# A change to a kernel

A Trainium2 kernel in raw Bass. Each change is traced through the code before it is run; then its result is given, and at the end why.

## The inputs

From the reference program:

~~~python
kernel_name = 'mk_conv_attn_hybrid_d4_conv_nchw256_880e36'
~~~

The reference program's inputs, by name, type and shape:

~~~text
x: float32 [2, 256, 48, 48]
L0_conv_ln_g: float32 [256]
L0_conv_ln_b: float32 [256]
L0_conv_pos_scale: float32 [1]
L0_conv_in_proj_w: float32 [1024, 256]
L0_conv_out_proj_w: float32 [256, 512]
L0_conv_conv_w_f: float32 [512, 4]
L0_conv_conv_b_f: float32 [512]
L0_conv_xproj_w_f: float32 [48, 512]
L0_conv_dtproj_w_f: float32 [512, 16]
L0_conv_dtproj_b_f: float32 [512]
L0_conv_A_log_f: float32 [512, 16]
L0_conv_D_f: float32 [512]
L0_conv_conv_w_b: float32 [512, 4]
L0_conv_conv_b_b: float32 [512]
L0_conv_xproj_w_b: float32 [48, 512]
L0_conv_dtproj_w_b: float32 [512, 16]
L0_conv_dtproj_b_b: float32 [512]
L0_conv_A_log_b: float32 [512, 16]
L0_conv_D_b: float32 [512]
L1_conv_Wqkv: float32 [256, 768]
L1_conv_bqkv: float32 [768]
L1_conv_dw_w: float32 [256, 1, 3, 3]
L1_conv_dw_b: float32 [256]
L1_conv_Wproj: float32 [256, 256]
L1_conv_bproj: float32 [256]
L1_conv_bn1_g: float32 [256]
L1_conv_bn1_b: float32 [256]
L1_conv_bn1_m: float32 [256]
L1_conv_bn1_v: float32 [256]
L1_conv_alpha1: float32 [1]
L1_conv_Wfc1: float32 [256, 2048]
L1_conv_bfc1: float32 [2048]
L1_conv_Wfc2: float32 [2048, 256]
L1_conv_bfc2: float32 [256]
L1_conv_bn2_g: float32 [256]
L1_conv_bn2_b: float32 [256]
L1_conv_bn2_m: float32 [256]
L1_conv_bn2_v: float32 [256]
L1_conv_alpha2: float32 [1]
L2_attn_W_embed: float32 [3, 768, 256]
L2_attn_b_embed: float32 [3, 768]
L2_attn_W_out: float32 [256, 768]
L2_attn_b_out: float32 [256]
L2_ffn_W_gat: float32 [256, 16]
L2_ffn_att_src: float32 [4, 4]
L2_ffn_att_dst: float32 [4, 4]
L2_ffn_b_gat: float32 [16]
L2_ffn_ln_gamma: float32 [16]
L2_ffn_ln_beta: float32 [16]
L2_ffn_W1: float32 [4, 256, 512]
L2_ffn_b1: float32 [4, 512]
L2_ffn_W2: float32 [4, 512, 256]
L2_ffn_b2: float32 [4, 256]
L2_ffn_edge_index: int32 [2, 1048576]
L3_attn_q_weight: float32 [256, 256]
L3_ffn_gate_w: float32 [256, 8]
L3_ffn_gate_b: float32 [8]
L3_ffn_w1: float32 [8, 256, 1024]
L3_ffn_b1: float32 [8, 1024]
L3_ffn_w2: float32 [8, 1024, 256]
L3_ffn_b2: float32 [8, 256]
~~~

## The kernel

This version passes the check below. Parts that the changes do not touch are left out, as marked.

~~~python
import concourse.bass as bass
from concourse import mybir
from contextlib import ExitStack
import numpy as np
F32 = mybir.dt.float32
I32 = mybir.dt.int32
I16 = mybir.dt.int16
BF16 = mybir.dt.bfloat16
ALU = mybir.AluOpType
ACT = mybir.ActivationFunctionType
AX = mybir.AxisListType
P = 128
NB = 2
C = 256
KC = C // P
HW = 48
L = HW * HW
M = NB * L
T = 384
NT = L // T
BANK = 512
DI = 512
JD = DI // P
DS = 16
DR = 16
TAP = 4
HALO = TAP - 1
PR = DR + 1 + 2 * DS
MT = 461
MC = -(-L // MT)
NCH = 2 * NB * MC
STEPS = DS * JD
PAIR = STEPS // 2
def sems(nc, ctx, *names):
    return [ctx.enter_context(nc.semaphore(n)) for n in names]
def fresh(nc, used):
    with nc.Block() as block:
        @block.sync
        def _(sp):
            for s in used:
                sp.sem_clear(s)
class Core:
    pass
def load_constants(nc, ctx, k, A):
    with ExitStack() as own:
        (loaded,) = sems(nc, own, "loaded")
        with nc.Block() as block:
            @block.sync
            def _(sp):
                n = 0
                for b in range(NB):
                    sp.dma_start(k.X[:, :, b * L:(b + 1) * L],
                                 A["x"][b].rearrange("(k p) n -> p k n", p=P)).then_inc(loaded, 16)
                    n += 16
                for dst, name in ((k.ident, "c_ident"), (k.mean_w, "c_mean"), (k.group_w, "c_group")):
                    sp.dma_start(dst[:], A[name]).then_inc(loaded, 16)
# ... lines 57 to 62 stand in the diff
    N = k.N if N is None else N
    with ExitStack() as ctx:
        xs = ctx.enter_context(nc.sbuf_tensor(k.name("xs"), [P, DEEP, T], F32))
        sq = ctx.enter_context(nc.sbuf_tensor(k.name("sq"), [P, DEEP, KC, T], F32))
        rstd = ctx.enter_context(nc.sbuf_tensor(k.name("rstd"), [P, DEEP, TT], F32))
        used = sems(nc, ctx, "x_summed", "mean_ready", "centered", "squared", "sq_summed", "var_ready", "rooted",
                    "inverted", "spread", "normalized")
        x_summed, mean_ready, centered, squared, sq_summed, var_ready, rooted, inverted, spread, normalized = used
        with nc.Block() as block:
            @block.gpsimd
            def _(pool):
                for s in range(NT + 2):
                    if s < NT:
                        if s >= DEEP:
                            pool.wait_ge(mean_ready, s - DEEP + 1)
                        at = bass.ds(b * L + s * T, T)
                        pool.tensor_tensor(xs[:, s % DEEP, :], k.X[:, 0, at], k.X[:, 1, at], ALU.add).then_inc(x_summed, 1)
                    if s >= 2:
                        v = s - 2
                        pool.wait_ge(squared, v + 1)
                        pool.tensor_tensor(sq[:, v % DEEP, 0, :], sq[:, v % DEEP, 0, :], sq[:, v % DEEP, 1, :], ALU.add)\
                            .then_inc(sq_summed, 1)
            @block.tensor
            def _(pe):
                for s in range(NT + 2):
                    if s < NT:
                        pe.wait_ge(x_summed, s + 1)
                        if s >= DEEP:
# ... lines 91 to 96 stand in the diff
                        if v >= DEEP:
                            pe.wait_ge(normalized, v - DEEP + 1)
                        for t in range(TT):
# ... lines 100 to 105 stand in the diff
                        for t in range(TT):
                            mm = pe.matmul(k.PS[:, DEEP + v % DEEP, P + t * P:2 * P + t * P],
                                           rstd[:, v % DEEP, t:t + 1].broadcast_to([P, P]), k.ident[:],
                                           start=True, stop=True)
                        mm.then_inc(spread, 1)
            @block.vector
            def _(dve):
                for s in range(NT + 2):
                    if s < NT:
                        dve.wait_ge(mean_ready, s + 1)
                        mean = k.PS[:, s % DEEP, :T].rearrange("p (o t) -> p o t", o=1).broadcast_to([P, KC, T])
                        dve.tensor_tensor(N[:, :, s * T:(s + 1) * T], k.X[:, :, bass.ds(b * L + s * T, T)],
                                          mean, ALU.subtract).then_inc(centered, 1)
                    if 1 <= s <= NT:
                        v = s - 1
                        dve.wait_ge(rooted, v + 1)
                        dve.reciprocal(rstd[:, v % DEEP, :], rstd[:, v % DEEP, :]).then_inc(inverted, 1)
                    if s >= 2:
                        v = s - 2
                        dve.wait_ge(spread, v + 1)
                        root = k.PS[:, DEEP + v % DEEP, P:P + T].rearrange("p (o t) -> p o t", o=1)\
                                .broadcast_to([P, KC, T])
                        n = N[:, :, v * T:(v + 1) * T]
                        dve.tensor_tensor(n, n, root, ALU.mult).then_inc(normalized, 1)
            @block.scalar
            def _(act):
                for s in range(NT + 1):
                    if s < NT:
                        act.wait_ge(centered, s + 1)
                        if s >= DEEP:
                            act.wait_ge(var_ready, s - DEEP + 1)
                        act.activation(sq[:, s % DEEP, :, :], N[:, :, s * T:(s + 1) * T], ACT.Square)\
                           .then_inc(squared, 1)
                    if s >= 1:
                        v = s - 1
                        act.wait_ge(var_ready, v + 1)
                        if v >= DEEP:
                            act.wait_ge(spread, v - DEEP + 1)
                        act.activation(rstd[:, v % DEEP, :], k.PS[:, DEEP + v % DEEP, 0:TT], ACT.Sqrt, bias=eps[:])\
                           .then_inc(rooted, 1)
        fresh(nc, used)
def chunk(g):
    b, r = divmod(g, 2 * MC)
    rev, i = divmod(r, MC)
    return b, rev, MC - 1 - i if rev else i
def tokens(g):
    b, _, c = chunk(g)
    at = c * MT
    return b, at, min(MT, L - at)
def wide(g):
    return tokens(g)[2]
def is_fwd(g):
    return g < NCH and not chunk(g)[1]
def is_rev(g):
    return 0 <= g < NCH and chunk(g)[1] == 1
def fwd_before(g):
    return sum(is_fwd(x) for x in range(g))
def rev_before(g):
    return sum(is_rev(x) for x in range(g))
def step_at(S):
    g, s = divmod(S, STEPS)
    p, r = divmod(s, PAIR)
    return g, p, r // 2, 2 * p + r % 2
def mamba(nc, k, A):
    with ExitStack() as ctx:
        def sb(name, shape, dt=F32):
            return ctx.enter_context(nc.sbuf_tensor(k.name(name), shape, dt))
        w = Core()
        w.w_in = sb("w_in", [P, KC, 2 * DI])
        w.w_out = sb("w_out", [P, JD, C])
        w.w_x = sb("w_x", [P, 2, JD, PR])
        w.w_dt = sb("w_dt", [DR + 1, 2, DI])
# ... lines 178 to 187 left out
def mamba_input(nc, k, A, w):
    with ExitStack() as ctx:
# ... lines 190 to 212 left out
        with nc.Block() as block:
# ... lines 214 to 234 left out
            def _(pool):
                pool.memset(w.pad[:], 0.0).then_inc(padded, 1)
                pool.wait_ge(params, 160)
                for d in range(2):
                    for j in range(JD):
                        pool.tensor_scalar(w.ddiag[:, d, j, :], k.ident[:], w.vec[:, d, j, 1:2], None, ALU.mult)
# ... lines 241 to 247 left out
def mamba_chunks(nc, ctx, k, A, w):
    def sb(name, shape, dt=F32):
        return ctx.enter_context(nc.sbuf_tensor(k.name(name), shape, dt))
# ... lines 251 to 269 left out
    PS = k.PS
# ... lines 271 to 299 left out
    with nc.Block() as block:
# ... lines 301 to 394 left out
        def _(pe):
# ... lines 396 to 464 left out
            def out(g, m, half):
                if half == 0:
# ... lines 467 to 474 left out
                    pe.matmul(PS[:, m, :wide(g)], k.ident[:], XR[:, m, :wide(g)], start=True, stop=False)
# ... lines 476 to 480 left out
            def first(g, p):
# ... lines 482 to 498 left out
                for j in range(2 * p, 2 * p + 2):
                    pe.matmul(PS[:, j, :wide(g)], w.ddiag[:, rev, j, :], XS[:, g % 2, j, :wide(g)], start=True, stop=False)
                    if rev:
                        pe.matmul(PS[:, j, :wide(g)], k.ident[:], YF[:, j, :wide(g)], start=False, stop=False)
# ... lines 503 to 511 left out
            for S in range(STEPS * NCH):
# ... lines 513 to 515 left out
                pe.matmul(PS[:, j, :wide(g)], k.ident[:], G[:, S % 4, :wide(g)], start=False, stop=(n == DS - 1))\
# ... lines 517 to 952 left out
def linear_attention_block(nc, k, A, b):
    with ExitStack() as ctx:
        def sb(name, shape, dt=F32):
            return ctx.enter_context(nc.sbuf_tensor(k.name(name), shape, dt))
# ... lines 957 to 959 left out
        TT = sb("TT", [P, KC, L])
# ... lines 961 to 967 left out
        with ExitStack() as own:
            def sbo(name, shape, dt=F32):
                return own.enter_context(nc.sbuf_tensor(k.name(name), shape, dt))
# ... lines 971 to 985 left out
            with nc.Block() as block:
                @block.sync
                def _(sp):
                    n = 0
                    for dst, name in ((vec, "l1_vec"), (w_qkv, "l1_w_qkv"), (w_pr, "l1_w_proj"), (dw, "l1_dw"),
                                      (hmask, "c_head")):
                        sp.dma_start(dst[:], A[name]).then_inc(l1_loaded, 16)
                        n += 16
                    for dst, src in ((bkv[:], A["l1_bkv"].broadcast_to([P, 2 * C])),
                                     (alpha[:], A["l1_alpha"].broadcast_to([P, 2]))):
                        sp.dma_start(dst, src).then_inc(l1_loaded, 16)
                        n += 16
                    assert n == 112
                    for dst, name in ((w1, "l1_w_fc1"), (w2, "l1_w_fc2"), (b1, "l1_b_fc1")):
                        sp.dma_start(dst[:], A[name]).then_inc(fc_loaded, 16)
# ... lines 1001 to 1049 left out
                def _(pool):
                    pool.memset(IMG[:], 0.0)
                    pool.wait_ge(l1_loaded, 112)
                    for t in range(TAPS * TAPS):
                        pool.tensor_scalar(dwd[:, t, :], k.ident[:], dw[:, 1, t:t + 1], None, ALU.mult)
# ... lines 1055 to 1062 left out
            with nc.Block() as block:
# ... lines 1064 to 1123 left out
                def _(act):
# ... lines 1125 to 1148 left out
                    for n in range(NQ + 1):
                        if n < NQ:
                            c, m = n // KC, n % KC
                            act.wait_ge(tt_raw, n + 1)
                            tt = TT[:, m, c * T:(c + 1) * T]
                            act.activation(tt, tt, ACT.Identity, bias=SB[:, m, 0, 1:2], scale=SB[:, m, 0, 0:1])\
                               .then_inc(tt_done, 1)
                        if n >= 1:
                            c, m = (n - 1) // KC, (n - 1) % KC
                            act.wait_ge(tt_done, n)
                            act.activation(FF[:, m, c * T:(c + 1) * T], TT[:, m, c * T:(c + 1) * T], ACT.Identity,
# ... lines 1160 to 1162 left out
                def _(dve):
# ... lines 1164 to 1185 left out
                    for n in range(NQ):
                        c, m = n // KC, n % KC
                        dve.wait_ge(pr_ready, n + 1)
                        dve.scalar_tensor_tensor(TT[:, m, c * T:(c + 1) * T], k.PS[:, n % 4, :T],
# ... lines 1190 to 1203 left out
        two_layer(nc, ctx, k, lambda i, c: TT[:, i, bass.ds(c * T, T)], lambda i, m: w1[:, i, m * P:(m + 1) * P], lambda m: b1[:, m:m + 1],
# ... lines 1205 to 1209 left out
S = L // 3
ST = S // P
S2 = S // 2
def softmax_attention(nc, k, A, b):
    norm_image(nc, k, b, k.eps5)
    with ExitStack() as ctx:
        def sb(name, shape, dt=F32):
            return ctx.enter_context(nc.sbuf_tensor(k.name(name), shape, dt))
# ... lines 1218 to 1231 left out
        with nc.Block() as block:
# ... lines 1233 to 1238 left out
            def _(pe):
                for t in range(ST):
                    if t >= 2:
                        pe.wait_ge(xv_done, t - 1)
                    for i in range(KC):
                        mm = pe.transpose(k.PS[:, t % 2, i * P:(i + 1) * P], k.N[:, i, 2 * S + t * P:2 * S + (t + 1) * P],
                                          k.ident[:])
# ... lines 1246 to 1256 left out
        with nc.Fori(0, NH) as h:
            with nc.Block() as block:
# ... lines 1259 to 1264 left out
                def _(pe):
# ... lines 1266 to 1286 left out
                    for t in range(ST + 1):
# ... lines 1288 to 1296 left out
                        if t >= 1:
                            v = t - 1
                            pe.wait_ge(p_done, v + 1)
                            for g in range(2):
                                if v >= 1:
                                    pe.wait_ge(pt_done, 2 * (v - 1) + g + 1)
                                for a in range(3):
                                    kt = 3 * g + a
                                    mm = pe.transpose(k.PS[:, 4 + g, a * P:(a + 1) * P], PR[:, v % 2, kt * P:(kt + 1) * P],
                                                      k.ident[:])
# ... lines 1307 to 1408 left out
class EdgeLists:
    def __init__(self, nc, ctx, k, edges, h):
        def sb(name, shape, dt=I32):
            return ctx.enter_context(nc.sbuf_tensor(k.name(name), shape, dt))
# ... lines 1413 to 1417 left out
    def move(self, sp):
        for dst, w in ((self.V, 0), (self.DSTS, 1)):
            src = self.edges[w].rearrange("(p c) -> p c", p=P)[:, bass.ds(self.h * EH, EH)]
            sp.dma_start(dst[:], src).then_inc(self.edges_in, 16)
# ... lines 1422 to 1440 left out
def split_block(nc, k, blk, held, g):
    with ExitStack() as ctx:
        def sb(name, shape, dt=I32):
            return ctx.enter_context(nc.sbuf_tensor(k.name(name), shape, dt))
# ... lines 1445 to 1465 left out
        with nc.Block() as block:
# ... lines 1467 to 1522 left out
            def _(pe):
                with pe.If(held > 0):
                    pe.wait_ge(count_done, 1)
                    pe.matmul(k.PS[0:1, 1, 0:P], lim[:, NU:NU + 1], k.ident[:], start=True, stop=True).then_inc(count_row, 1)
        fresh(nc, used)
def split_edges(nc, k, A, g):
    with ExitStack() as own:
# ... lines 1530 to 1534 left out
        with nc.Block() as block:
            @block.sync
            def _(sp):
                sp.dma_start(g.iota_b[:], A["c_iota"].broadcast_to([P, BW])).then_inc(g.iota_in, 16)
                for dst, name in ((g.w1, "l2_w1"), (g.w2, "l2_w2"), (g.b1, "l2_b1"), (g.b2, "l2_b2")):
                    sp.dma_start(dst[:], A[name]).then_inc(g.w_loaded, 16)
            @block.tensor
            def _(pe):
                for h in range(NU):
                    mm = pe.matmul(k.PS[0:1, 0, h * P:(h + 1) * P], k.cnt[:, h:h + 1], k.ident[:], start=True, stop=True)
# ... lines 1545 to 1565 left out
def graph_features(nc, k, A, g):
    DEEP = 3
    TT = T // P
    NG = NB * NT
    with ExitStack() as ctx:
        def sb(name, shape, dt=F32):
            return ctx.enter_context(nc.sbuf_tensor(k.name(name), shape, dt))
        xs = sb("xs", [P, DEEP, T])
        sq = sb("sq", [P, DEEP, KC, T])
        rstd = sb("rstd", [P, DEEP, TT])
# ... lines 1576 to 1585 left out
        used = sems(nc, ctx, "x_summed", "mean_ready", "centered", "squared", "sq_summed", "var_ready", "rooted",
                    "inverted", "spread", "normalized", "h_ready", "h_scaled", "gs_done", "block_in", "last_done",
                    "count_done", "count_row", "lists_done", "lists_out")
        (x_summed, mean_ready, centered, squared, sq_summed, var_ready, rooted,
         inverted, spread, normalized, h_ready, h_scaled, gs_done, block_in, last_done,
         count_done, count_row, lists_done, lists_out) = used
        with nc.Block() as block:
            @block.gpsimd
            def _(pool):
                for s in range(NG + 2):
# ... lines 1596 to 1600 left out
                    if s >= 2:
                        v = s - 2
                        pool.wait_ge(squared, v + 1)
                        pool.tensor_tensor(sq[:, v % DEEP, 0, :], sq[:, v % DEEP, 0, :], sq[:, v % DEEP, 1, :], ALU.add)\
                            .then_inc(sq_summed, 1)
            @block.tensor
            def _(pe):
                for s in range(NG + 3):
                    if s < NG:
# ... lines 1610 to 1612 left out
                        pe.matmul(k.PS[:, s % DEEP, :T], k.mean_w[:], xs[:, s % DEEP, :], start=True, stop=True)\
                          .then_inc(mean_ready, 1)
                    if 1 <= s <= NG:
                        v = s - 1
                        pe.wait_ge(sq_summed, v + 1)
                        if v >= DEEP:
                            pe.wait_ge(normalized, v - DEEP + 1)
                        for t in range(TT):
                            mm = pe.matmul(k.PS[:, DEEP + v % DEEP, t:t + 1], sq[:, v % DEEP, 0, t * P:(t + 1) * P],
                                           k.mean_w[:, 0:1], start=True, stop=True)
                        mm.then_inc(var_ready, 1)
                    if 2 <= s <= NG + 1:
                        v = s - 2
                        pe.wait_ge(inverted, v + 1)
                        for t in range(TT):
                            mm = pe.matmul(k.PS[:, DEEP + v % DEEP, P + t * P:2 * P + t * P],
                                           rstd[:, v % DEEP, t:t + 1].broadcast_to([P, P]), k.ident[:],
                                           start=True, stop=True)
                        mm.then_inc(spread, 1)
                    if s >= 3:
# ... lines 1633 to 1635 left out
                        for t in range(TT):
                            at = v * T + t * P
                            for i in range(KC):
                                mm = pe.matmul(k.PS[:, 6 + b, (c * TT + t) * HE:(c * TT + t + 1) * HE],
# ... lines 1640 to 1644 left out
                pe.matmul(k.PS[0:1, 0, 0:P], lim[:, NU:NU + 1], k.ident[:], start=True, stop=True).then_inc(count_row, 1)
            @block.scalar
            def _(act):
                for s in range(NG + 1):
# ... lines 1649 to 1654 left out
                    if s >= 1:
# ... lines 1656 to 1659 left out
                        act.activation(rstd[:, v % DEEP, :], k.PS[:, DEEP + v % DEEP, 0:TT], ACT.Sqrt, bias=k.eps5[:])\
# ... lines 1661 to 1679 left out
            def _(dve):
# ... lines 1681 to 1734 left out
                def heads(b):
# ... lines 1736 to 1745 left out
                    for w in range(2):
                        dst = (g.GS if w == 0 else g.GD)[:, at, 0:E2]
                        dve.tensor_reduce(dst, tmp[:, w, :, :].rearrange("p t (h e) -> p t h e", e=E2), AX.X, ALU.add)\
# ... lines 1749 to 1776 left out
def graph_mixture(nc, k, A):
    with ExitStack() as top:
        g = Core()
        def keep(name, shape, dt=F32):
            return top.enter_context(nc.sbuf_tensor(k.name(name), shape, dt))
# ... lines 1782 to 1791 left out
        with ExitStack() as own:
            def sbo(name, shape, dt=F32):
                return own.enter_context(nc.sbuf_tensor(k.name(name), shape, dt))
# ... lines 1795 to 1816 left out
def graph_tables(nc, k, g):
    with ExitStack() as ctx:
        def sb(name, shape, dt=F32):
            return ctx.enter_context(nc.sbuf_tensor(k.name(name), shape, dt))
# ... lines 1821 to 1874 left out
def block_sums(nc, k, g, blk, longest, held):
    with ExitStack() as ctx:
        def sb(name, shape, dt=F32):
            return ctx.enter_context(nc.sbuf_tensor(k.name(name), shape, dt))
# ... lines 1879 to 2063 left out
def gates(nc, k, g):
    with ExitStack() as ctx:
        def sb(name, shape, dt=F32):
            return ctx.enter_context(nc.sbuf_tensor(k.name(name), shape, dt))
# ... lines 2068 to 2083 left out
        with nc.Block() as block:
# ... lines 2085 to 2182 left out
            def _(pe):
                pe.wait_ge(ge_done, 1)
                for n in range(2):
                    mm = pe.transpose(k.PS[0:2 * TM, n, 0:P], GE[:, 2 * n:2 * n + 2, :].rearrange("p e t -> p (e t)"),
                                      k.ident[:])
# ... lines 2188 to 2197 left out
def gated_experts(nc, k, A, g):
    with ExitStack() as ctx:
        def sb(name, shape, dt=F32):
            return ctx.enter_context(nc.sbuf_tensor(k.name(name), shape, dt))
# ... lines 2202 to 2296 left out
def transposed_image(nc, k, dst):
    with ExitStack() as own:
        used = sems(nc, own, "t_ready", "t_done")
        t_ready, t_done = used
        with nc.Block() as block:
            @block.tensor
            def _(pe):
                for t in range(LT):
                    if t >= 4:
                        pe.wait_ge(t_done, t - 3)
                    for i in range(KC):
                        mm = pe.transpose(k.PS[:, t % 4, i * P:(i + 1) * P], k.N[:, i, t * P:(t + 1) * P], k.ident[:])
                    mm.then_inc(t_ready, 1)
            @block.vector
            def _(dve):
                for t in range(LT):
                    dve.wait_ge(t_ready, t + 1)
                    dve.tensor_copy(dst[:, t, :], k.PS[:, t % 4, 0:C]).then_inc(t_done, 1)
        fresh(nc, used)
def sigmoid_attention(nc, k, A, b):
    with ExitStack() as ctx:
        def sb(name, shape, dt=F32):
            return ctx.enter_context(nc.sbuf_tensor(k.name(name), shape, dt))
# ... lines 2320 to 2347 left out
                                    pe.wait_ge(val_used, c + 1)
                                    pe.sem_inc(k.turns, 1)
                                for o in range(KC):
                                    mm = pe.matmul(k.PS[:, 4 + 2 * u + o, :T], XT[:, m, o * P:(o + 1) * P],
                                                   AT[:, m % NA, :], start=(m == 0), stop=(m == LT - 1))
                                mm.then_inc(att_used if m < FREE else val_ready, 1)
            @block.scalar
            def _(act):
                act.sem_inc(att_done, NA)
                act.sem_inc(att_used, FREE)
                act.sem_inc(val_ready, 1)
                with act.Fori(0, NT // 2) as i:
                    for u in range(2):
                        c = i * 2 + u
                        for m in range(LT):
                            act.wait_ge(sc_ready, c * LT + m + 1)
                            act.sem_inc(k.turns, 1)
                            if m == NA - 1:
                                act.wait_ge(val_ready, c + 1)
                            elif m < NA:
                                act.wait_ge(att_used, c * FREE + LT - NA + m + 1)
                            else:
                                act.wait_ge(att_used, c * FREE + FREE + m - NA + 1)
                            act.sem_inc(k.turns, 1)
                            act.activation(AT[:, m % NA, :], k.PS[:, m % NA, :T], ACT.Sigmoid).then_inc(att_done, 1)
            @block.vector
            def _(dve):
                dve.sem_inc(val_used, 2)
                with dve.Fori(0, NT // 2) as i:
                    for u in range(2):
                        c = i * 2 + u
                        dve.wait_ge(val_ready, c + 2)
                        dve.sem_inc(k.turns, 1)
                        x = k.X[:, :, bass.ds(b * L + c * T, T)]
                        dve.tensor_tensor(x, x, k.PS[:, 4 + 2 * u:4 + 2 * u + KC, :T], ALU.add).then_inc(val_used, 1)
        fresh(nc, used)
def sigmoid_input(nc, k, A, b, w_q, QT, XT):
    DEEP = 3
    TT = T // P
    with ExitStack() as ctx:
        def sb(name, shape, dt=F32):
            return ctx.enter_context(nc.sbuf_tensor(k.name(name), shape, dt))
        xs = sb("xs", [P, DEEP, T])
        sq = sb("sq", [P, DEEP, KC, T])
        rstd = sb("rstd", [P, DEEP, TT])
        used = sems(nc, ctx, "w_in", "x_summed", "mean_ready", "centered", "squared", "sq_summed", "var_ready", "rooted",
                    "inverted", "spread", "normalized", "t_ready", "t_done", "q_ready", "q_done")
        (w_in, x_summed, mean_ready, centered, squared, sq_summed, var_ready, rooted,
         inverted, spread, normalized, t_ready, t_done, q_ready, q_done) = used
        with nc.Block() as block:
            @block.sync
            def _(sp):
                sp.dma_start(w_q[:], A["l3_w_q"]).then_inc(w_in, 16)
            @block.gpsimd
            def _(pool):
                for s in range(NT + 2):
                    if s < NT:
                        if s >= DEEP:
                            pool.wait_ge(mean_ready, s - DEEP + 1)
                        at = bass.ds(b * L + s * T, T)
                        pool.tensor_tensor(xs[:, s % DEEP, :], k.X[:, 0, at], k.X[:, 1, at], ALU.add).then_inc(x_summed, 1)
                    if s >= 2:
                        v = s - 2
                        pool.wait_ge(squared, v + 1)
                        pool.tensor_tensor(sq[:, v % DEEP, 0, :], sq[:, v % DEEP, 0, :], sq[:, v % DEEP, 1, :], ALU.add)\
                            .then_inc(sq_summed, 1)
            @block.tensor
            def _(pe):
                for s in range(NT + 3):
                    if s < NT:
                        pe.wait_ge(x_summed, s + 1)
                        if s >= 2:
# ... lines 2420 to 2425 stand in the diff
                        if v >= 2:
                            pe.wait_ge(normalized, v - 1)
                        for t in range(TT):
                            mm = pe.matmul(k.PS[:, 2 + v % 2, t:t + 1], sq[:, v % DEEP, 0, t * P:(t + 1) * P],
                                           k.mean_w[:, 0:1], start=True, stop=True)
                        mm.then_inc(var_ready, 1)
                    if s >= 3:
                        v = s - 3
                        pe.wait_ge(normalized, v + 1)
                        if v == 0:
                            pe.wait_ge(w_in, 16)
                        for m in range(KC):
                            if v:
                                pe.wait_ge(q_done, KC * (v - 1) + m + 1)
                            for i in range(KC):
# ... lines 2441 to 2446 stand in the diff
                        for t in range(TT):
                            mm = pe.matmul(k.PS[:, 2 + v % 2, P + t * P:2 * P + t * P],
                                           rstd[:, v % DEEP, t:t + 1].broadcast_to([P, P]), k.ident[:],
                                           start=True, stop=True)
                        mm.then_inc(spread, 1)
                    if s >= 3:
                        for t in range(TT * (s - 3), TT * (s - 2)):
                            if t >= 2:
                                pe.wait_ge(t_done, t - 1)
                            for i in range(KC):
                                mm = pe.transpose(k.PS[:, 4 + t % 2, i * P:(i + 1) * P], k.N[:, i, t * P:(t + 1) * P],
                                                  k.ident[:])
                            mm.then_inc(t_ready, 1)
            @block.scalar
            def _(act):
                for s in range(NT + 3):
                    if s < NT:
                        act.wait_ge(centered, s + 1)
                        if s >= DEEP:
                            act.wait_ge(var_ready, s - DEEP + 1)
                        act.activation(sq[:, s % DEEP, :, :], k.N[:, :, s * T:(s + 1) * T], ACT.Square)\
                           .then_inc(squared, 1)
                    if 1 <= s <= NT:
                        v = s - 1
                        act.wait_ge(var_ready, v + 1)
                        if v >= DEEP:
                            act.wait_ge(spread, v - DEEP + 1)
                        act.activation(rstd[:, v % DEEP, :], k.PS[:, 2 + v % 2, 0:TT], ACT.Sqrt, bias=k.eps5[:])\
                           .then_inc(rooted, 1)
                    if s >= 3:
                        v = s - 3
                        for m in range(KC):
                            act.wait_ge(q_ready, KC * v + m + 1)
                            act.activation(QT[:, m, v * T:(v + 1) * T], k.PS[:, 6 + m, :T], ACT.Copy).then_inc(q_done, 1)
            @block.vector
            def _(dve):
                for s in range(NT + 3):
                    if s < NT:
                        dve.wait_ge(mean_ready, s + 1)
                        mean = k.PS[:, s % 2, :T].rearrange("p (o t) -> p o t", o=1).broadcast_to([P, KC, T])
                        dve.tensor_tensor(k.N[:, :, s * T:(s + 1) * T], k.X[:, :, bass.ds(b * L + s * T, T)],
                                          mean, ALU.subtract).then_inc(centered, 1)
                    if 1 <= s <= NT:
                        v = s - 1
                        dve.wait_ge(rooted, v + 1)
                        dve.reciprocal(rstd[:, v % DEEP, :], rstd[:, v % DEEP, :]).then_inc(inverted, 1)
                    if 2 <= s <= NT + 1:
                        v = s - 2
                        dve.wait_ge(spread, v + 1)
                        root = k.PS[:, 2 + v % 2, P:P + T].rearrange("p (o t) -> p o t", o=1).broadcast_to([P, KC, T])
                        n = k.N[:, :, v * T:(v + 1) * T]
                        dve.tensor_tensor(n, n, root, ALU.mult).then_inc(normalized, 1)
                    if s >= 3:
                        for t in range(TT * (s - 3), TT * (s - 2)):
                            dve.wait_ge(t_ready, t + 1)
                            dve.tensor_copy(XT[:, t, :], k.PS[:, 4 + t % 2, 0:C]).then_inc(t_done, 1)
        fresh(nc, used)
NE = 8
F = 4 * C
FBE = F // P
CAP = (5 * M // 4 + NE - 1) // NE
RT = 120
NR = CAP // RT
CH = CAP // 2
END = float(NE * CAP + 1)
NO_SLOT = 8192.0
ZN = 9
ZW = NE * CAP * C // (P * ZN)
def route_images(nc, k, A, st):
    DEEP = 3
    TT = T // P
    NV = NB * NT
    QV = 3
    QT_ = QV * TT
    NQ = NV // QV
    with ExitStack() as ctx:
        def sb(name, shape, dt=F32):
            return ctx.enter_context(nc.sbuf_tensor(k.name(name), shape, dt))
        xs = sb("xs", [P, DEEP, T])
        sq = sb("sq", [P, DEEP, KC, T])
        rstd = sb("rstd", [P, DEEP, TT])
        XT = sb("XT5", [P, TM, C])
        LG = sb("LG", [P, QT_, NE])
        OH = sb("OH", [P, QT_, NE])
        POS = sb("POS", [P, QT_, NE])
        red = sb("red", [P, 6, QT_])
        SI = sb("SI", [P, TM], I32)
        PF = sb("PF", [P, QT_ + 1, NE])
        tri = sb("tri", [P, P])
        ones = sb("ones", [P, P])
        key = sb("key", [P, NE])
        gate_w = sb("gate_w", [P, KC, NE])
        gate_b = sb("gate_b", [P, NE])
        used = sems(nc, ctx, "x_summed", "mean_ready", "centered", "squared", "sq_summed", "var_ready", "rooted",
                    "inverted", "spread", "normalized", "t_ready", "t_done", "gate_in", "lg_ready", "lg_shifted", "lg_exp",
                    "oh_done", "count_ready", "slot_done")
        (x_summed, mean_ready, centered, squared, sq_summed, var_ready, rooted,
         inverted, spread, normalized, t_ready, t_done, gate_in, lg_ready, lg_shifted, lg_exp,
         oh_done, count_ready, slot_done) = used
        def ring(v):
            return slice(v % NT * T, (v % NT + 1) * T)
        def each(ap):
            return ap.rearrange("p (t o) -> p t o", o=1).broadcast_to([P, QT_, NE])
        def every(ap):
            return ap.rearrange("p (o e) -> p o e", o=1).broadcast_to([P, QT_, NE])
        with nc.Block() as block:
            @block.sync
            def _(sp):
                sp.dma_start(gate_w[:], A["l3_gate_w"]).then_inc(gate_in, 16)
                sp.dma_start(tri[:], A["c_tri"]).then_inc(gate_in, 16)
                sp.dma_start(gate_b[:], A["l3_gate_b"].broadcast_to([P, NE])).then_inc(gate_in, 16)
                sp.dma_start(key[:], A["c_key"].broadcast_to([P, NE])).then_inc(gate_in, 16)
                for e in range(2):
                    load_expert(sp, A, st, e)
            @block.gpsimd
            def _(pool):
                def scatter(t):
                    if t % QT_ == 0:
                        pool.wait_ge(slot_done, t // QT_ + 1)
                        pool.wait_ge(t_done, t + QT_)
                        if t == 0:
                            pool.wait_ge(k.buf_clear, 16 * ZN)
                    pool.indirect_dma_start(
                        out=k.buf_dram, out_offset=bass.IndirectOffsetOnAxis(ap=SI[:, t:t + 1], axis=0),
                        in_=XT[:, t, :], in_offset=None, bounds_check=NE * CAP - 1, oob_is_err=False)\
                        .then_inc(k.row_sent, 16)
                for s in range(NV + 2):
                    if s < NV:
                        if s >= DEEP:
                            pool.wait_ge(mean_ready, s - DEEP + 1)
                        pool.tensor_tensor(xs[:, s % DEEP, :], k.X[:, 0, s * T:(s + 1) * T], k.X[:, 1, s * T:(s + 1) * T],
                                           ALU.add).then_inc(x_summed, 1)
                    if s >= 2:
                        v = s - 2
                        pool.wait_ge(squared, v + 1)
                        pool.tensor_tensor(sq[:, v % DEEP, 0, :], sq[:, v % DEEP, 0, :], sq[:, v % DEEP, 1, :], ALU.add)\
                            .then_inc(sq_summed, 1)
                    if s >= 2 * QV + 3:
                        for t in range(TT):
                            scatter(TT * (s - 2 * QV - 3) + t)
                for t in range(TT * (NV + 2 - 2 * QV - 3), TM):
                    scatter(t)
                pool.wait_ge(k.row_sent, 16 * TM)
            @block.tensor
            def _(pe):
                def count(q):
                    oh = OH[:].rearrange("p t e -> p (t e)")
                    pe.wait_ge(oh_done, q + 1)
                    pe.matmul(k.PS[:, 6 + q % 2, P:P + QT_ * NE], tri[:], oh, start=True, stop=True)
                    pe.matmul(k.PS[:, 6 + q % 2, 2 * P:2 * P + QT_ * NE], ones[:], oh, start=True, stop=True)\
                      .then_inc(count_ready, 1)
                for s in range(NV + 3):
                    if s < NV:
                        pe.wait_ge(x_summed, s + 1)
                        if s >= 2:
# ... lines 2602 to 2607 stand in the diff
                        if v >= 2:
                            pe.wait_ge(normalized, v - 1)
                        for t in range(TT):
                            mm = pe.matmul(k.PS[:, 2 + v % 2, t:t + 1], sq[:, v % DEEP, 0, t * P:(t + 1) * P],
                                           k.mean_w[:, 0:1], start=True, stop=True)
                        mm.then_inc(var_ready, 1)
                    if s >= 3:
                        v = s - 3
                        q, r = divmod(v, QV)
                        pe.wait_ge(normalized, v + 1)
                        if v == 0:
                            pe.wait_ge(gate_in, 64)
                        if r == 0 and q >= 2:
                            pe.wait_ge(slot_done, q - 1)
                        for t in range(TT):
                            n, at = TT * v + t, (v % NT) * T + t * P
                            if n >= 2:
                                pe.wait_ge(t_done, n - 1)
                            for i in range(KC):
                                mm = pe.transpose(k.PS[:, 4 + n % 2, i * P:(i + 1) * P], k.N[:, i, at:at + P], k.ident[:])
                            mm.then_inc(t_ready, 1)
                        for t in range(TT):
                            at, lg = (v % NT) * T + t * P, (r * TT + t) * NE
                            for i in range(KC):
# ... lines 2632 to 2637 stand in the diff
                        for t in range(TT):
                            mm = pe.matmul(k.PS[:, 2 + v % 2, P + t * P:2 * P + t * P],
                                           rstd[:, v % DEEP, t:t + 1].broadcast_to([P, P]), k.ident[:],
                                           start=True, stop=True)
# ... lines 2642 to 2647 stand in the diff
                def exp(q):
                    act.wait_ge(lg_shifted, q + 1)
                    act.activation(LG[:], LG[:], ACT.Exp).then_inc(lg_exp, 1)
                for s in range(NV + 3):
                    if s < NV:
                        act.wait_ge(centered, s + 1)
                        if s >= DEEP:
                            act.wait_ge(var_ready, s - DEEP + 1)
                        act.activation(sq[:, s % DEEP, :, :], k.N[:, :, ring(s)], ACT.Square).then_inc(squared, 1)
                    if 1 <= s <= NV:
                        v = s - 1
                        act.wait_ge(var_ready, v + 1)
                        if v >= DEEP:
                            act.wait_ge(spread, v - DEEP + 1)
                        act.activation(rstd[:, v % DEEP, :], k.PS[:, 2 + v % 2, 0:TT], ACT.Sqrt, bias=k.eps5[:])\
                           .then_inc(rooted, 1)
                    if s >= 3:
                        for n in range(TT * (s - 3), TT * (s - 2)):
                            act.wait_ge(t_ready, n + 1)
                            act.activation(XT[:, n, :], k.PS[:, 4 + n % 2, 0:C], ACT.Copy).then_inc(t_done, 1)
                    if s >= 2 * QV and s % QV == 0:
                        exp(s // QV - 2)
                exp(NQ - 1)
            @block.vector
            def _(dve):
                mx, total, prb, pos, base, kept = (red[:, i, :] for i in range(6))
                def shift(q):
                    dve.wait_ge(lg_ready, QV * (q + 1))
                    logits = k.PS[:, 6 + q % 2, 0:QT_ * NE].rearrange("p (t e) -> p t e", e=NE)
                    dve.tensor_tensor(LG[:], logits, every(gate_b[:]), ALU.add)
                    dve.drain()
                    dve.tensor_reduce(mx, LG[:], AX.X, ALU.max)
                    dve.drain()
                    dve.tensor_tensor(LG[:], LG[:], each(mx), ALU.subtract).then_inc(lg_shifted, 1)
                def choose(q):
                    dve.wait_ge(lg_exp, q + 1)
                    dve.tensor_reduce(total, LG[:], AX.X, ALU.add)
                    dve.drain()
                    dve.reciprocal(total, total)
                    dve.drain()
                    dve.tensor_tensor(LG[:], LG[:], each(total), ALU.mult)
                    dve.drain()
                    dve.tensor_reduce(prb, LG[:], AX.X, ALU.max)
                    dve.drain()
                    dve.tensor_tensor(OH[:], LG[:], each(prb), ALU.is_equal)
                    dve.drain()
                    dve.tensor_tensor(POS[:], OH[:], every(key[:]), ALU.mult)
                    dve.drain()
                    dve.tensor_reduce(base, POS[:], AX.X, ALU.max)
                    dve.drain()
                    dve.tensor_tensor(OH[:], POS[:], each(base), ALU.is_equal).then_inc(oh_done, 1)
                    dve.drain()
                    dve.tensor_scalar(base, base, -1.0, END, ALU.mult, ALU.add)
                def place(q):
                    at = slice(q * QT_, (q + 1) * QT_)
                    dve.wait_ge(count_ready, q + 1)
                    tot = k.PS[:, 6 + q % 2, 2 * P:2 * P + QT_ * NE].rearrange("p (t e) -> p t e", e=NE)
                    for e in range(NE):
                        dve.tensor_tensor_scan(PF[:, 1:QT_ + 1, e], tot[:, :, e], OH[:, :, e], PF[:, 0, e:e + 1],
                                               ALU.add, ALU.max)
                    dve.drain()
                    dve.tensor_tensor(POS[:], k.PS[:, 6 + q % 2, P:P + QT_ * NE].rearrange("p (t e) -> p t e", e=NE),
                                      PF[:, 0:QT_, :], ALU.add)
                    dve.drain()
                    dve.tensor_copy(PF[:, 0, :], PF[:, QT_, :])
                    dve.tensor_tensor(POS[:], POS[:], OH[:], ALU.mult)
                    dve.drain()
                    dve.tensor_reduce(pos, POS[:], AX.X, ALU.add)
                    dve.drain()
                    dve.tensor_scalar(pos, pos, -1.0, None, ALU.add)
                    dve.drain()
                    dve.tensor_scalar(kept, pos, float(CAP), None, ALU.is_lt)
# ... lines 2720 to 2758 left out
def capacity_mixture(nc, k, A, out):
    with ExitStack() as top:
        st = Core()
        def keep(name, shape, dt=F32):
            return top.enter_context(nc.sbuf_tensor(k.name(name), shape, dt))
# ... lines 2764 to 2780 left out
def experts(nc, ctx, k, A, st):
    def sb(name, shape, dt=F32):
        return ctx.enter_context(nc.sbuf_tensor(k.name(name), shape, dt))
# ... lines 2784 to 2795 left out
    with nc.Block() as block:
# ... lines 2797 to 2811 left out
        def _(pe):
            def turn(e, t):
# ... lines 2814 to 2818 left out
                for c in range(KC):
                    mm = pe.transpose(k.PS[:, t % 2, c * RT:(c + 1) * RT], XR[:, e % 2, t, c * P:(c + 1) * P],
                                      k.ident[0:RT, 0:RT])
# ... lines 2822 to 2890 left out
def combine(nc, k, st, out):
    GN = GT * P
    with ExitStack() as ctx:
        def sb(name, shape, dt=F32):
            return ctx.enter_context(nc.sbuf_tensor(k.name(name), shape, dt))
# ... lines 2896 to 2902 left out
        with nc.Block() as block:
# ... lines 2904 to 2945 left out
            def _(pe):
                for n in range(NG):
                    if n >= 2:
                        pe.wait_ge(yt_added, n - 1)
                    for i in range(KC):
                        pe.matmul(k.PS[:, 2 * (n % 2) + i, :GN], k.ident[:], k.X[:, i, n * GN:(n + 1) * GN], start=True,
                                  stop=False)
                    pe.wait_ge(y_clean, n + 1)
                    for t in range(GT):
                        for i in range(KC):
                            mm = pe.matmul(k.PS[:, 2 * (n % 2) + i, t * P:(t + 1) * P], OK[:, n % 2, t, i * P:(i + 1) * P],
                                           k.ident[:], start=False, stop=(t == GT - 1))
# ... lines 2958 to 2971 left out
def build(nc, A, out, start=0, upto=99):
    with ExitStack() as ctx:
# ... lines 2974 to 2980 left out
        k.ident = ctx.enter_context(nc.sbuf_tensor("ident", [P, P], F32))
        k.mean_w = ctx.enter_context(nc.sbuf_tensor("mean_w", [P, P], F32))
# ... lines 2983 to 2985 left out
        k.PS = ctx.enter_context(nc.psum_tensor("PS", [P, 8, BANK], F32))
# ... lines 2987 to 3111 left out
~~~

## The check

Each version is built for the chip and then run in the instruction-level simulator with its race detector on. The run must end, and the outputs must be finite and agree with the reference within bounds. A version can fail by a data race, a semaphore race, a deadlock, NaN or inf, wrong values, a read of memory that it has not written, or a refusal by the build. The simulator fills memory that was never written with NaN and refuses most reads of bytes that still belong to an earlier tile.

## Change 1, to the kernel above

~~~diff
--- before.py
+++ after.py
@@ -57,6 +57,9 @@
                     n += 16
                 sp.wait_ge(loaded, n)
         fresh(nc, [loaded])
+def spin(pe, k, dst, n):
+    wide = k.ident[:].rearrange("p (o n) -> p o n", o=1).broadcast_to([P, n, P])
+    pe.matmul(dst, k.mean_w[:], wide, start=True, stop=True)
 def norm_image(nc, k, b, eps, N=None):
     DEEP = 3
     TT = T // P
@@ -91,6 +94,7 @@
                             pe.wait_ge(centered, s - DEEP + 1)
                         pe.matmul(k.PS[:, s % DEEP, :T], k.mean_w[:], xs[:, s % DEEP, :], start=True, stop=True)\
                           .then_inc(mean_ready, 1)
+                    spin(pe, k, k.PS[:, 7, :T], TT)
                     if 1 <= s <= NT:
                         v = s - 1
                         pe.wait_ge(sq_summed, v + 1)
@@ -100,6 +104,7 @@
                             mm = pe.matmul(k.PS[:, DEEP + v % DEEP, t:t + 1], sq[:, v % DEEP, 0, t * P:(t + 1) * P],
                                            k.mean_w[:, 0:1], start=True, stop=True)
                         mm.then_inc(var_ready, 1)
+                    spin(pe, k, k.PS[:, 7, :T], TT)
                     if s >= 2:
                         v = s - 2
                         pe.wait_ge(inverted, v + 1)
@@ -2420,6 +2425,7 @@
                             pe.wait_ge(centered, s - 1)
                         pe.matmul(k.PS[:, s % 2, :T], k.mean_w[:], xs[:, s % DEEP, :], start=True, stop=True)\
                           .then_inc(mean_ready, 1)
+                    spin(pe, k, k.PS[:, 4 + s % 2, C:2 * C], KC)
                     if 1 <= s <= NT:
                         v = s - 1
                         pe.wait_ge(sq_summed, v + 1)
@@ -2441,6 +2447,7 @@
                                 mm = pe.matmul(k.PS[:, 6 + m, :T], w_q[:, i, m * P:(m + 1) * P],
                                                k.N[:, i, v * T:(v + 1) * T], start=(i == 0), stop=(i == KC - 1))
                             mm.then_inc(q_ready, 1)
+                    spin(pe, k, k.PS[:, 4 + s % 2, C:2 * C], KC)
                     if 2 <= s <= NT + 1:
                         v = s - 2
                         pe.wait_ge(inverted, v + 1)
@@ -2602,6 +2609,7 @@
                             pe.wait_ge(centered, s - 1)
                         pe.matmul(k.PS[:, s % 2, :T], k.mean_w[:], xs[:, s % DEEP, :], start=True, stop=True)\
                           .then_inc(mean_ready, 1)
+                    spin(pe, k, k.PS[:, 4 + s % 2, C:2 * C], KC)
                     if 1 <= s <= NV:
                         v = s - 1
                         pe.wait_ge(sq_summed, v + 1)
@@ -2632,6 +2640,7 @@
                                 mm = pe.matmul(k.PS[:, 6 + q % 2, lg:lg + NE], k.N[:, i, at:at + P], gate_w[:, i, :],
                                                start=(i == 0), stop=(i == KC - 1))
                         mm.then_inc(lg_ready, 1)
+                    spin(pe, k, k.PS[:, 4 + s % 2, C:2 * C], KC)
                     if 2 <= s <= NV + 1:
                         v = s - 2
                         pe.wait_ge(inverted, v + 1)
@@ -2642,6 +2651,8 @@
                         mm.then_inc(spread, 1)
                     if s >= 2 * QV + 1 and (s - 1) % QV == 0:
                         count((s - 1) // QV - 2)
+                for _ in range(4):
+                    spin(pe, k, k.PS[:, 4, C:2 * C], KC)
                 count(NQ - 1)
             @block.scalar
             def _(act):
~~~

### Trace

1. The hunks, in order:
   - New `spin(pe, k, dst, n)`: one matmul, stationary `k.mean_w`, moving `k.ident` repeated n times, with no wait and no increment.
   - `norm_image`: two spins per trip into `PS[:, 7, :T]`, n=TT=3.
   - `sigmoid_input`: two spins per trip into `PS[:, 4 + s % 2, C:2 * C]`, n=KC=2.
   - `route_images`: the same two spins per trip, then four into bank 4 before `count(NQ - 1)`.

2. Is the operand legal? `mean_w` and `ident` are F32 SBUF tensors [128,128]. The view is [128,n,128] with step 0 in the middle, so 384 or 256 moving columns. The destination has 384 columns (1536 bytes), or 256 columns at byte 1024 of a 2048-byte bank. Each fits one bank, and the output is fp32 in PSUM. `load_constants` fills both sources and waits `sp.wait_ge(loaded, n)`. Element counts match; whether the builder objects to a 3-D moving operand against a 2-D destination is not printed.

3. Does bank 7 collide in `norm_image`? The means use `s % DEEP`, banks 0 to 2; variance and spread use `DEEP + v % DEEP`, banks 3 to 5. Nothing in that block reads or writes bank 7, and the spins share TensorE's queue, whose matmuls start and complete in program order according to the Trainium skill's TensorE page. The spins neither increment nor wait, so the semaphore counts there are unchanged. Closed by those bank indices.

4. Can `start=True` in banks 4 and 5 spoil an accumulation? It clears status bits over the whole bank, not data. Those banks otherwise hold only transposes in these two functions, and no running sum. The i=0 and i=1 transposes fill columns 0:128 and 128:256; the spin writes 256:512. The values therefore do not overlap.

5. Who reads banks 4 and 5 in `sigmoid_input`? VectorE does: `dve.tensor_copy(XT[:, t, :], k.PS[:, 4 + t % 2, 0:C])`, released by `t_ready`. At s=3, TensorE transposes t=0,1,2 into banks 4,5,4. t=2 needs `t_done >= 1`, so only copy 0 is known finished; copies 1 (bank 5) and 2 (bank 4) may be open.

6. At s=4 the first spin writes bank 4, columns 256:512. Is copy 2 finished by then? TensorE's waits in between are `x_summed >= 5` and `centered >= 3`. The third `centered` increment comes from VectorE's trip 2, before its trip 3 copies. `x_summed` comes from Pool, whose trip 4 depends on `mean_ready >= 2` and an earlier `squared`; neither follows copy 2. Nothing orders the TensorE write after the VectorE read of bank 4.

7. Does the pattern persist? At trip s, the last transpose of trip s−1 is t=3s−10, with the parity of s, so the first spin targets exactly the bank whose copy has just been released. At s=5: t=5, bank 5. At the last trip, s=8: t=14, bank 4; since NT=6, even the `centered` wait is gone, as is `1 <= s <= NT`.

8. Does the second spin fare better? At s=4 it follows `normalized >= 2`. VectorE's mult for v=1 is in trip 3, ahead of that trip's copies. Copy 2 may still be open, in bank 4 again.

9. Do disjoint columns excuse this? The Trainium skill's PSUM page says collisions are by bank and 32-partition quadrant, whichever columns are touched, and that the hardware neither arbitrates nor stalls. Both accesses cover all 128 partitions. The transposes themselves respect this: `pe.wait_ge(t_done, t - 1)` frees the bank before it is rewritten. The spin has no such wait, so the suspicion stands.

10. `route_images`: the reader is ScalarE, `act.activation(XT[:, n, :], k.PS[:, 4 + n % 2, 0:C], ACT.Copy)`. At s=4 copy 2 of bank 4 may be open; `centered >= 3` precedes it. The second spin follows transposes 3,4,5 in banks 5,4,5. Transpose 5 needs `t_done >= 4`, so copy 4 in bank 4 may be open when that spin writes bank 4. The four closing spins follow transposes whose last bank-4 copy is likewise not waited for. The same fault occurs.

11. No semaphore changes, so neither a deadlock nor a semaphore race arises; results stay column-disjoint, so wrong values are not the expected first sign. The leading fault is the unordered TensorE write against a VectorE read of one PSUM bank from s=4 in `sigmoid_input`, repeated against ScalarE in `route_images`. What remains open is whether the detector works by bank rather than by byte, and the builder's view of the operand shape. The forecast is a data race by PSUM bank conflict.

Verdict before the run: it fails with a data race (chance of passing: 14 in 100).

### Result

The version failed with a data race.

~~~text
PsumBankConflict: PSUM bank conflict (core 0): DVE READ(PS) and the earlier PE WRITE(PS) both use PSUM bank 4, partitions 0-31, and nothing orders them: the earlier instruction is PE instruction #6202 and engine DVE is only synchronized with PE instructions through #6192.
Prior Instruction I-31175 :  PE Matmult out=[dt.float32@PS_set+2304:[[4096, 128], [1, 256]]] in=[dt.float32@ident_set:[[128, 128], [0, 2], [1, 128]], dt.float32@mean_w_set:[[128, 128], [1, 128]]] start_tensor_calc=True stop_tensor_calc=True tile_size=(128, 128) tile_position=(0, 0) 
Current Instruction I-31391 : DVE TensorCopy wait:S[t_ready]>=3 out=[dt.float32@XT3_164_set+512:[[4608, 128], [1, 256]]] in=[dt.float32@PS_set+2048:[[4096, 128], [1, 256]]]  update:S[t_done]++1
~~~

## Trying a fix

Step 6 found this fault: t_ready>=3 and XT3 offset 512 identify DVE copy 2 of bank 4, known only through PE #6192, while spin write #6202 has columns 256:512. Steps 8 and 10 cover the siblings. Each spin needs a bank whose readers PE has waited for.

~~~diff
--- before.py
+++ after.py
@@ -2426,10 +2426,10 @@
                         pe.matmul(k.PS[:, s % 2, :T], k.mean_w[:], xs[:, s % DEEP, :], start=True, stop=True)\
                           .then_inc(mean_ready, 1)
-                    spin(pe, k, k.PS[:, 4 + s % 2, C:2 * C], KC)
                     if 1 <= s <= NT:
                         v = s - 1
-                        pe.wait_ge(sq_summed, v + 1)
                         if v >= 2:
                             pe.wait_ge(normalized, v - 1)
+                        spin(pe, k, k.PS[:, 2 + v % 2, C:2 * C], KC)
+                        pe.wait_ge(sq_summed, v + 1)
                         for t in range(TT):
                             mm = pe.matmul(k.PS[:, 2 + v % 2, t:t + 1], sq[:, v % DEEP, 0, t * P:(t + 1) * P],
@@ -2448,7 +2448,8 @@
                                                k.N[:, i, v * T:(v + 1) * T], start=(i == 0), stop=(i == KC - 1))
                             mm.then_inc(q_ready, 1)
-                    spin(pe, k, k.PS[:, 4 + s % 2, C:2 * C], KC)
                     if 2 <= s <= NT + 1:
                         v = s - 2
+                        pe.wait_ge(centered, min(s, NT))
+                        spin(pe, k, k.PS[:, (s - 1) % 2, C:2 * C], KC)
                         pe.wait_ge(inverted, v + 1)
                         for t in range(TT):
@@ -2610,10 +2611,10 @@
                         pe.matmul(k.PS[:, s % 2, :T], k.mean_w[:], xs[:, s % DEEP, :], start=True, stop=True)\
                           .then_inc(mean_ready, 1)
-                    spin(pe, k, k.PS[:, 4 + s % 2, C:2 * C], KC)
                     if 1 <= s <= NV:
                         v = s - 1
-                        pe.wait_ge(sq_summed, v + 1)
                         if v >= 2:
                             pe.wait_ge(normalized, v - 1)
+                        spin(pe, k, k.PS[:, 2 + v % 2, C:2 * C], KC)
+                        pe.wait_ge(sq_summed, v + 1)
                         for t in range(TT):
                             mm = pe.matmul(k.PS[:, 2 + v % 2, t:t + 1], sq[:, v % DEEP, 0, t * P:(t + 1) * P],
@@ -2641,7 +2642,8 @@
                                                start=(i == 0), stop=(i == KC - 1))
                         mm.then_inc(lg_ready, 1)
-                    spin(pe, k, k.PS[:, 4 + s % 2, C:2 * C], KC)
                     if 2 <= s <= NV + 1:
                         v = s - 2
+                        pe.wait_ge(centered, min(s, NV))
+                        spin(pe, k, k.PS[:, (s - 1) % 2, C:2 * C], KC)
                         pe.wait_ge(inverted, v + 1)
                         for t in range(TT):
@@ -2653,5 +2655,5 @@
                         count((s - 1) // QV - 2)
                 for _ in range(4):
-                    spin(pe, k, k.PS[:, 4, C:2 * C], KC)
+                    spin(pe, k, k.PS[:, 0, C:2 * C], KC)
                 count(NQ - 1)
             @block.scalar
~~~

Waiting on normalized frees the variance bank before the first spin; waiting on centered frees the old mean bank before the second and closing spins. Square s-1 already needs centered >= s before the root behind the inverted wait, so the earlier wait should not deadlock. Later start=True matmuls replace the spin values wherever they are read. The left-out DVE loop in route_images remains a small risk. Chance of passing: 90 in 100.

The patched version passed the check.

The run confirms that all the moved spins together satisfy the detector; no hunk was tested alone, and the patched version was not run on a chip. It cures the fault: each moved spin follows a wait that covers its bank's last reader in the block, where the bank has been read. For `route_images` this rests on VectorE lines that are left out, which only the check vouches for. It keeps 12 of 18 spins in `sigmoid_input`, 24 of 30 inside `route_images`' loop, and all four closing ones. From v=2 on, each first spin now stands behind the `normalized` wait, which the variance matmuls already had.

## Why change 1 failed

The deciding rule is in the message and the Trainium skill's PSUM page: collision goes by bank and 32-partition quadrant, not by column. Before the change only transposes wrote banks 4 and 5 in these two functions, each from the third tile on after a wait on the copy two tiles back. On a chip the skill measured errors and wrong reads for such overlaps; this kernel was not run there.

The trace in hindsight. The forecast before the run was right. Steps 5, 6 and 8 decided it. Recounting 3s−10 gives 2, 5 and 14 at s=4, 5 and 8, as step 7 has. Step 6 puts the first spin ahead, and the try followed it. If waits take no number, mean, spin, three variances, four query products and a spin make the ten from #6192 to #6202, so the reported write is more likely the second spin of step 8, with the same cause. The result settles both doubts of step 11: the detector goes by bank, and the builder took the `[0, 2]` broadcast operand. The message does not name the second place, step 10 in `route_images`; recounted, copies 2, 4 and 34 are uncovered, and the patched version moves those spins to banks already released.

To carry over. When a filler matmul is put into unused columns of a PSUM bank, list every ScalarE and VectorE access, read or write, to that bank in the quadrants that the filler writes. Find the waits that order each one before the filler or after it, directly or through a chain; disjoint columns order nothing.
